# A change to a kernel

A Trainium2 kernel in raw Bass. Each change is traced through the code before it is run; then its result is given, and at the end why.

## The inputs

From the reference program:

~~~python
kernel_name = 'mk_seq_postln_d2_jaxref_r4_7f2bab'
~~~

The reference program's inputs, by name, type and shape:

~~~text
L0_attn_x: float32 [4, 1024, 256]
L0_attn_w_qkv: float32 [768, 256]
L0_attn_w_out: float32 [256, 256]
L0_ffn_W_r: float32 [256, 256]
L0_ffn_W_k: float32 [256, 256]
L0_ffn_W_v: float32 [256, 256]
L0_ffn_mu_r: float32 [256]
L0_ffn_mu_k: float32 [256]
L1_attn_Wq: float32 [256, 256]
L1_attn_bq: float32 [256]
L1_attn_Wk: float32 [256, 256]
L1_attn_bk: float32 [256]
L1_attn_Wv: float32 [256, 256]
L1_attn_bv: float32 [256]
L1_attn_Wo: float32 [256, 256]
L1_attn_bo: float32 [256]
L1_attn_random_features: float32 [16, 64]
L1_ffn_ln1_g: float32 [256]
L1_ffn_ln1_b: float32 [256]
L1_ffn_Wqkv: float32 [256, 768]
L1_ffn_Wproj: float32 [256, 256]
L1_ffn_ln2_g: float32 [256]
L1_ffn_ln2_b: float32 [256]
L1_ffn_Wgate: float32 [256, 8]
L1_ffn_W1: float32 [8, 256, 1024]
L1_ffn_b1: float32 [8, 1024]
L1_ffn_W2: float32 [8, 1024, 256]
L1_ffn_b2: float32 [8, 256]
~~~

## The kernel

This version passes the check below. Parts that the changes do not touch are left out, as marked.

~~~python
from collections import namedtuple
from contextlib import ExitStack
import numpy as np
import concourse.bass as bass
from concourse import mybir
ALU = mybir.AluOpType
ACT = mybir.ActivationFunctionType
AX = mybir.AxisListType
F32 = mybir.dt.float32
BF16 = mybir.dt.bfloat16
U32 = mybir.dt.uint32
P = 128
B, T, D = 4, 1024, 256
NT = T // P
NC = D // P
H, HD = 16, 16
HG = 4
NG = H // HG
WINDOW = 64
HALF = HD // 2
SCALE = HD ** -0.5
SLOTS = 6
KS = SLOTS * HD
KM = KS + 3
WQ = P + WINDOW
E_, F_, TOPK = 8, 1024, 2
# ... lines 27 to 32 left out
BANK = 512
# ... lines 34 to 36 left out
def semaphores(nc, ctx, prefix, names):
    made = {n: ctx.enter_context(nc.semaphore(f"{prefix}_{n}")) for n in names.split()}
    return named(dict(made, all=[h for n, h in made.items() if not n.endswith("_gathered")]))
def zero(pool, sems):
    for x in sems.all:
        pool.sem_clear(x)
def clear(nc, sems):
    with nc.Block() as block:
        @block.gpsimd
        def _(pool):
            zero(pool, sems)
def dve_chain(dve, sem):
    count = [0]
    def link(ins):
        count[0] += 1
# ... lines 52 to 115 stand in the diff
        steps, done, queues = [], set(), {}
        for x in beside(*[x for x in parts if x[0]]):
            queues.setdefault((queue_of.get(x[0], "prep"), x[1]), []).append(x)
            moved = True
            while moved:
                moved = False
                for q in queues.values():
                    while q and done.issuperset(behind(q[0])):
# ... lines 124 to 138 stand in the diff
        self.last_exp = {x[1:3]: self.order[x] for x in steps if x[0] == "exp"}
        self.last_values = {x[1:3]: self.order[x] for x in steps if x[0] == "values"}
        self.first = {}
        for x in steps:
            self.first.setdefault((x[0],) + x[1:3] if x[0] == "exp" else x[:2], x)
    def wait_bank(self, eng, x, s):
# ... lines 145 to 192 stand in the diff
            for x in plan.steps:
                kind, g = x[:2]
                q, n = u.qk[g % 3], order.get(x)
# ... lines 196 to 205 stand in the diff
                    t = x[2]
                    pe.wait_ge(s.added, n + 1)
# ... lines 208 to 214 stand in the diff
                    pe.wait_ge(s.m_parts, g + 1)
# ... lines 216 to 225 stand in the diff
                                  skip_group_check=True)
                        for h in heads:
                            ins = pe.matmul(out[:, h % 2, :], q[0:KS, h, P * t:P * t + P], q[0:KS, HG + h, k0:k0 + w],
# ... lines 229 to 236 left out
                    ins.then_inc(s.max_ready, 1)
                elif kind == "exp":
                    t, (heads, a, e) = x[2:]
                    if t == 0:
# ... lines 241 to 247 stand in the diff
                                  skip_group_check=True)
                        for h in heads:
                            ins = pe.matmul(out[:, h % 2, :], q[0:KM, HG + h, P * t:P * t + P], q[0:KM, h, q0:q0 + w],
                                            start=False, stop=True, skip_group_check=True)
                    else:
                        h, first = heads[0], a == P * t
                        if first:
                            pe.matmul(r[:, 0:P], u.id16[:, :], u.causal_k[:, :], start=True, stop=True,
                                      skip_group_check=True)
                        ins = pe.matmul(r[:, 0:e - a], q[0:KM, HG + h, P * t:P * t + P], q[0:KM, h, a:e],
# ... lines 258 to 277 stand in the diff
                elif kind == "out":
                    pe.wait_ge(s.o_read, g + 1)
                    plan.wait_bank(pe, x, s)
# ... lines 281 to 283 left out
                    ins.then_inc(s.out_ready, 1)
        @block.scalar
        def _(act):
            for x in plan.steps:
                kind, g = x[:2]
                n = order.get(x)
                if kind == "exp":
                    t, (heads, a, e) = x[2:]
                    act.wait_ge(s.exp_ready, n + 1)
# ... lines 293 to 299 stand in the diff
                    else:
                        act.activation(u.probs[t % 2][:, heads[0], a:e], u.psum[:, plan.bank[x], 0:e - a],
                                       ACT.Exp, scale=SCALE).then_inc(s.exp_done, 1)
# ... lines 303 to 309 stand in the diff
                    act.activation(u.split[n % 3][:, 1, :], u.rest[n % 2][:, :], ACT.Copy).then_inc(s.mid_done, 1)
                elif kind == "rows":
                    act.wait_ge(s.rows_ready, g + 1)
                    if g:
# ... lines 314 to 321 stand in the diff
                        act.wait_ge(s.out_ready, 2 * g)
                    act.activation(u.ot_sb[:, :], u.ot[:, :], ACT.Copy).then_inc(s.o_read, 1)
        @block.vector
        def _(dve):
            link = dve_chain(dve, s.chain)
            def rotate(x):
                _, g, t = x
                i = order[x]
                dve.wait_ge(s.pj_ready, i + 1)
                if i >= 2:
                    dve.wait_ge(s.added, i - 1)
                r = u.psum[:, plan.bank[("proj", g, t)], :]
                dve.tensor_tensor(u.product[i % 2][:, :, :, :],
# ... lines 335 to 346 stand in the diff
                    dve.wait_ge(s.rows_ready, g)
                link(dve.tensor_copy(u.mparts[:, 0:32], m))
                link(dve.tensor_tensor(u.mrest[:, :], m, u.mparts[:, 0:32], ALU.subtract))
                link(dve.tensor_copy(u.mparts[:, 32:64], u.mrest[:, :]))
                dve.tensor_tensor(u.mparts[:, 64:96], u.mrest[:, :], u.mparts[:, 32:64], ALU.subtract
                                  ).then_inc(s.m_parts, 1)
                dve.wait_ge(s.m_parts, g + 1)
            for x in plan.steps:
# ... lines 355 to 358 left out
                elif kind == "rest":
                    dve.wait_ge(s.high_done, n + 1)
                    if n >= 2:
                        dve.wait_ge(s.low_done, n - 1)
                    dve.tensor_tensor(u.rest[n % 2][:, :], u.psum[:, 6 + x[3], :], u.split[n % 3][:, 0, :], ALU.subtract
                                      ).then_inc(s.rest_done, 1)
# ... lines 365 to 371 stand in the diff
                        h = heads[0]
                        out = u.mneg[:, h, t:t + 1] if e == P * t + P else u.mhalf[:, h, t - 4:t - 3]
                        ins = dve.tensor_reduce(out, u.psum[:, plan.bank[x], 0:e - a], AX.X, ALU.max, negate=True)
                    ins.then_inc(s.max_read, 1)
                elif kind == "rows":
                    parts_of_maxima(g)
                elif kind == "out":
                    y = x[2]
                    dve.wait_ge(s.out_ready, n + 1)
                    r = u.psum[:, plan.bank[x], :].rearrange("p (t h x) -> p t h x", t=4, h=HG)
                    if n:
# ... lines 383 to 389 stand in the diff
        def _(pool):
            zero(pool, over)
            for x in plan.steps:
# ... lines 393 to 402 stand in the diff
                    ins.then_inc(s.added, 1)
                elif x[0] == "low":
                    pool.wait_ge(s.mid_done, n + 1)
# ... lines 406 to 413 stand in the diff
    cos, sin = np.cos(angle), np.sin(angle)
# ... lines 415 to 433 left out
def sbuf(nc, ctx, made, name, shape, dtype=F32):
    made[name] = ctx.enter_context(nc.sbuf_tensor(f"b_{name}", shape, dtype))
def attention_buffers(nc, ctx, u):
# ... lines 437 to 447 left out
    sbuf(nc, ctx, u, "mhalf", [P, HG, NT - 4])
    sbuf(nc, ctx, u, "mrest", [P, HG * NT])
# ... lines 450 to 457 stand in the diff
            sbuf(nc, ctx, u, f"{name}{i}", shape, dtype)
        u[name] = [u[f"{name}{i}"] for i in range(n)]
    psum = u["psum"]
# ... lines 461 to 463 left out
        ins = dve.bn_stats(u.bn[:, t, :], y[:, t, :])
    return ins
def norm_variance(dve, link, u, s):
    for t in range(NT):
        ins = dve.bn_aggr(u.mv[:, t, :], u.bn[:, t, :])
    link(ins)
    dve.tensor_scalar(u.var[:, :], u.mv[:, :, 1], EPS, None, ALU.add).then_inc(s.var_ready, 1)
# ... lines 471 to 482 left out
        ins = dve.tensor_scalar(out[:, t, :], y[:, t, :], u.mv[:, t, 0:1], u.rstd[:, t:t + 1],
                                ALU.subtract, ALU.mult)
# ... lines 485 to 487 left out
NORM_SEMS = " var_ready ln_done root_ready chain "
def turn_tiles(pe, src, u, s, chunks=range(NC), half_ready=None):
    for h in range(2):
        if half_ready is not None:
            pe.wait_ge(half_ready, h + 1)
        for c in chunks:
            for t in range(4):
                ins = pe.transpose(u.psum[:, 2 * c + h, P * t:P * t + P], src[:, 4 * h + t, P * c:P * c + P], u.id32[:, :])
            ins.then_inc(s.turned, 1)
def take_turned(act, dst, u, s, before, gain=None, offset=None, chunks=range(NC)):
    for h in range(2):
        for n, c in enumerate(chunks):
            act.wait_ge(s.turned, before + len(chunks) * h + n + 1)
            d = dst[:, c, BANK * h:BANK * h + BANK]
            if gain is None:
                act.activation(d, u.psum[:, 2 * c + h, :], ACT.Copy).then_inc(s.taken, 1)
            else:
                act.activation(d, u.psum[:, 2 * c + h, :], ACT.Identity, scale=gain[:, c:c + 1],
                               bias=offset[:, c:c + 1]).then_inc(s.taken, 1)
def pair_product(pe, bank, lhs, rhs, k):
    for t in range(2):
        for c in range(NC):
            ins = pe.matmul(bank[:, D * t:D * t + D], lhs[:, c, P * (2 * k + t):P * (2 * k + t + 1)], rhs[:, c, :],
                            start=(c == 0), stop=(c == NC - 1))
    return ins
# ... lines 513 to 518 left out
def scatter_slots(pool, u, slots_dram, gathered):
    for k in range(TOPK):
        for t in range(NT):
            pool.indirect_dma_start(
# ... lines 523 to 533 stand in the diff
            turn_tiles(pe, u.o, u, s, chunks=(1,))
            for k in range(4):
# ... lines 536 to 539 left out
                pair_product(pe, u.psum[:, 4 + k % 2, :], u.xt, u.wout, k).then_inc(s.pj_ready, 1)
            turn_tiles(pe, u.src, u, s, half_ready=s.x1_ready)
            for k in range(4):
                if k % 2 == 0:
                    pe.wait_ge(s.mix_r, k + 2)
                pair_product(pe, u.psum[:, 4 + k, :], u.xr, u.wr, k).then_inc(s.r_ready, 1)
# ... lines 546 to 559 left out
        def _(act):
# ... lines 561 to 579 left out
        def _(dve):
# ... lines 581 to 590 left out
            def mix(h, out, mu, done):
# ... lines 592 to 607 left out
            for k in range(4):
                arguments(k)
                h, c = divmod(k, NC)
                bank = u.psum[:, 2 * c + h, :]
# ... lines 612 to 626 left out
LIN_SEMS = ("turned taken x3_ready q_ready q_min q_exp q_done k_ready k_add k_min k_exp k_done v_ready v_done kv_ready kvm_done "
            "m_ready m_done a_ready a_done out_ready y_done res_ready") + NORM_SEMS
def linear_attention(nc, u, s, over):
    with nc.Block() as block:
        @block.tensor
        def _(pe):
# ... lines 633 to 668 left out
        def _(act):
# ... lines 670 to 686 left out
        def _(pool):
# ... lines 688 to 691 left out
        def _(dve):
# ... lines 693 to 731 left out
            for k in range(4):
                dve.wait_ge(s.out_ready, k + 1)
                dve.tensor_tensor(pair(u.y, k), u.psum[:, k, :], pair(u.src, k), ALU.add).then_inc(s.y_done, 1)
# ... lines 735 to 739 left out
            link(norm_stats(dve, u.x3, u, range(NT)))
# ... lines 741 to 753 stand in the diff
            sp.wait_ge(s.x4_ready, 1)
# ... lines 755 to 780 stand in the diff
                pe.matmul(out, u.upto[:, :], u.chosen[:, t, :], start=True, stop=False)
                for a in range(t):
                    pe.matmul(out, u.ones16[:, :], u.chosen[:, a, :], start=False, stop=False)
                ins = pe.matmul(out, u.ones16[:, :], u.before[:, :], start=False, stop=True)
# ... lines 785 to 796 stand in the diff
            for k in range(4):
                dve.wait_ge(s.pj_ready, k + 1)
# ... lines 799 to 804 left out
            dve.wait_ge(s.slots_gathered, 16 * TOPK * NT * (b + 1))
# ... lines 806 to 852 left out
        def _(pool):
# ... lines 854 to 868 left out
def experts(nc, u, s, slots_gathered, slots_dram, z_dram, w1_dram, b1_dram, w2_dram, b2_dram, x4_dram):
    weights_in = (s.w0_in, s.w1_in)
    gathered = (s.x0_gathered, s.x1_gathered)
    with nc.Block() as block:
        @block.sync
        def _(sp):
# ... lines 875 to 886 left out
        def _(pool):
# ... lines 888 to 907 left out
        def _(pe):
            def turn(e):
# ... lines 910 to 947 left out
        def _(act):
# ... lines 949 to 968 left out
        def _(dve):
# ... lines 970 to 975 left out
            dve.tensor_copy(u.slot_gates[:, :], u.psum[:, 1, 0:E_ * CT]).then_inc(s.entries_taken, 1)
            dve.wait_ge(s.entries_taken, 2)
            dve.wait_ge(s.consts_in, 32)
            for e in range(E_):
                for q in range(4):
# ... lines 981 to 983 left out
                    dve.tensor_tensor(u.ye[q][:, :, :], u.psum[:, q, :].rearrange("p (t d) -> p t d", t=2),
                                      u.b2b[:, e:e + 1, :].broadcast_to([P, 2, D]), ALU.add).then_inc(s.y_added, 1)
                    dve.wait_ge(s.y_added, 4 * e + q + 1)
                    for t in range(2):
                        column = CT * e + 2 * q + t
# ... lines 989 to 995 stand in the diff
    rows_in = [h for n, h in s._asdict().items() if n.startswith("x")]
    with nc.Block() as block:
        @block.sync
        def _(sp):
            def rows(dram, h):
                return dram[BANK * h:BANK * h + BANK, :].rearrange("(t p) d -> p t d", p=P)
            for h in range(halves):
# ... lines 1003 to 1008 stand in the diff
        @block.scalar
# ... lines 1010 to 1016 stand in the diff
                ins.then_inc(s.out_ready, 1)
            for h in range(halves):
                four = slice(4 * h, 4 * h + 4)
                act.wait_ge(s.var_ready, h + 1)
                act.activation(u.last_ln[:, four], u.last_var[:, four], ACT.Ln).then_inc(s.ln_done, 1)
                act.wait_ge(s.ln_done, h + 1)
                act.activation(u.last_root[:, four], u.last_ln[:, four], ACT.Exp, scale=-0.5).then_inc(s.root_ready, 1)
# ... lines 1024 to 1027 left out
        def _(dve):
            link = dve_chain(dve, s.chain)
            def statistics(h):
# ... lines 1031 to 1037 left out
                dve.tensor_scalar(u.last_var[:, 4 * h:4 * h + 4], u.last_mv[:, 4 * h:4 * h + 4, 1], EPS, None, ALU.add
                                  ).then_inc(s.var_ready, 1)
            def scale(h):
                four = slice(4 * h, 4 * h + 4)
                root, half = u.last_root[:, four], u.scales[:, four]
                dve.wait_ge(s.root_ready, h + 1)
                link(dve.tensor_tensor(half, root, root, ALU.mult))
                link(dve.tensor_tensor(half, half, u.last_var[:, four], ALU.mult))
                link(dve.tensor_scalar(half, half, -0.5, 1.5, ALU.mult, ALU.add))
# ... lines 1047 to 1052 stand in the diff
                scale(h - 1)
            scale(halves - 1)
def lasting_buffers(nc, ctx, u):
    for name, shape, dtype in (
            ("y", [P, NT, D], F32), ("id32", [P, P], F32),
            ("entry", [P, TOPK, NT, 2], U32), ("write_at", [P, TOPK, NT], U32), ("gate", [P, TOPK, NT], F32),
            ("bn", [P, NT, 6], F32), ("mv", [P, NT, 2], F32), ("var", [P, NT], F32), ("lnv", [P, NT], F32),
            ("root", [P, NT], F32), ("nt", [P, NT], F32), ("rstd", [P, NT], F32),
            ("ln2g", [P, NC], F32), ("ln2b", [P, NC], F32)):
        sbuf(nc, ctx, u, name, shape, dtype)
    u["psum"] = ctx.enter_context(nc.psum_tensor("b_psum", [P, 8, BANK], F32))
def layer_buffers(nc, ctx, u):
# ... lines 1065 to 1072 left out
    for name in "bk bv bo".split():
        sbuf(nc, ctx, u, name, [P, D])
# ... lines 1075 to 1083 stand in the diff
            ("expert", [P, TOPK, NT], F32), ("is_it", [P, TOPK, NT, E_], F32), ("pick", [P, TOPK, NT, E_], F32),
            ("place", [P, TOPK, NT], F32), ("keep", [P, TOPK, NT], F32),
# ... lines 1086 to 1088 left out
    def part(i, j):
# ... lines 1090 to 1093 left out
    u["x1t"] = flat[:, 0:NC * (T + 1)].rearrange("p (c t) -> p c t", c=NC)
# ... lines 1095 to 1100 stand in the diff
def set_up(nc, ctx, made, a, slots_dram, z_dram, x4_dram, later):
    u = named(made)
    loaded = ctx.enter_context(nc.semaphore("weights_in"))
    s = semaphores(nc, ctx, "first", "turned taken")
# ... lines 1105 to 1111 left out
    with nc.Block() as block:
        @block.sync
        def _(sp):
# ... lines 1115 to 1129 left out
        def _(dve):
# ... lines 1131 to 1136 left out
            for i, t in enumerate(bf16_tables):
                part = tables[:, sum(width[:i]):sum(width[:i + 1])]
# ... lines 1139 to 1146 left out
        def _(pool):
# ... lines 1148 to 1150 left out
        def _(pe):
            pe.wait_ge(loaded, 16 * (count + 3))
# ... lines 1153 to 1155 left out
        def _(act):
            take_turned(act, u.xt, u, s, 0)
def two_layers(nc, a, out):
# ... lines 1159 to 1165 stand in the diff
        att = semaphores(nc, ctx, "att", ATT_SEMS)
        mix = semaphores(nc, ctx, "mix", POST0_SEMS)
        lin = semaphores(nc, ctx, "lin", LIN_SEMS)
        rt = semaphores(nc, ctx, "route", ROUTE_SEMS)
        moe = semaphores(nc, ctx, "moe", MOE_SEMS)
        last = semaphores(nc, ctx, "last", LAST_SEMS)
        nc.scalar.preload_act_table_set("natural_log_exp_and_others")
        with ExitStack() as layer:
            made = dict(lasting)
            attention_buffers(nc, layer, made)
            layer_buffers(nc, layer, made)
# ... lines 1177 to 1188 stand in the diff
                sbuf(nc, layer, made, f"w1{i}", [P, NC, F_])
                sbuf(nc, layer, made, f"w2{i}", [P, NF, D])
# ... lines 1191 to 1205 left out
            sbuf(nc, layer, made, "last_mv", [P, B * NT, 2])
            for name in "last_var last_ln last_root scales shifts".split():
# ... lines 1208 to 1213 stand in the diff
    from concourse.bass_utils import run_bass_kernel_spmd as run
    x = {k: np.asarray(v) for k, v in inputs.items()}
    def rows(w):
        return np.ascontiguousarray(w.reshape(NC, P, -1).transpose(1, 0, 2))
    def cols(v):
# ... lines 1219 to 1246 left out
~~~

## The check

Each version is built for the chip and then run in the instruction-level simulator with its race detector on. The run must end, and the outputs must be finite and agree with the reference within bounds. A version can fail by a data race, a semaphore race, a deadlock, NaN or inf, wrong values, a read of memory that it has not written, or a refusal by the build. The simulator fills memory that was never written with NaN and refuses most reads of bytes that still belong to an earlier tile.

## Change 1, to the kernel above

~~~diff
--- before.py
+++ after.py
@@ -52,64 +52,76 @@
         ins.then_inc(sem, 1)
         dve.wait_ge(sem, count[0])
     return link
-Timing = namedtuple("Timing", "prep maxima out")
-WINDOWED = Timing(prep=((-1.6, -0.7), (-0.45, 0.45)), maxima=((-0.6, -0.02), (0.05, 0.85), (-0.1, 0.85)), out=0.454)
-CAUSAL = Timing(prep=((-1.6, -0.8), (-0.5, 0.3)), maxima=((-0.7, -0.06), (0.0, 0.812), (-0.2, 0.812)), out=0.524)
+Timing = namedtuple("Timing", "maxima out")
+WINDOWED = Timing(maxima=((-0.6, -0.02), (0.05, 0.85), (-0.1, 0.85)), out=0.454)
+CAUSAL = Timing(maxima=((-0.7, -0.06), (0.0, 0.812), (-0.2, 0.812)), out=0.524)
+PREP = ((-1.6, -0.75), (-0.3, 0.5), (2.05, 2.7), (4.02, 4.5))
+FETCH = (1.2, 1.6)
 class Script:
     RING = 4
     def __init__(self, windowed):
-        def pieces(t, keys):
-            if windowed:
+        groups = len(windowed)
+        def pieces(g, t, keys):
+            if windowed[g]:
                 return [((2 * j, 2 * j + 1), 0, 0) for j in range(2)]
             first, last = (0, P * t + P) if keys else (P * t, T)
             cuts = [first] + [c for c in (BANK,) if first < c < last] + [last]
             return [((h,), a, e) for h in range(HG) for a, e in zip(cuts[:-1], cuts[1:])]
-        time = WINDOWED if windowed else CAUSAL
+        def time(g):
+            return WINDOWED if windowed[g] else CAUSAL
         def prep(j):
             out = []
-            for t in range(NT + 1):
+            for t in range(NT + 2):
                 if t < NT:
                     out += [("proj", j, t), ("rotate", j, t), ("add", j, t)]
-                if t:
-                    out.append(("turn", j, t - 1))
-                if t in (4, 8):
-                    y = t // 4 - 1
-                    for kind in ("high", "rest", "mid", "low", "keep"):
-                        out += [(kind, j, y, a) for a in range(2)]
+                if t >= 2:
+                    out.append(("turn", j, t - 2))
+                if t in (5, 9):
+                    for kind in ("high", "rest", "mid", "low"):
+                        out += [(kind, j, (t - 5) // 4, a) for a in range(2)]
             return out
         def maxima(g):
-            return [("max", g, t, x) for t in range(NT) for x in pieces(t, True)] + [("rows", g)] if g < NG else []
+            return [("max", g, t, x) for t in range(NT) for x in pieces(g, t, True)] + [("rows", g)] if g < groups else []
         def exps(g):
             out = []
             for t in range(NT):
-                mine = [("exp", g, t, x) for x in pieces(t, False)]
+                mine = [("exp", g, t, x) for x in pieces(g, t, False)]
                 out += beside((mine, 0, 1), (values(g, t - 1), 0, 1)) if t else mine
             return out + values(g, NT - 1) + [("collect", g)]
         def values(g, t):
-            end = min(T, P * t + WQ) if windowed else T
+            end = min(T, P * t + WQ) if windowed[g] else T
             cuts = [P * t] + [c for c in (BANK,) if P * t < c < end] + [end]
             return [("values", g, t, x) for x in zip(cuts[:-1], cuts[1:])]
         def beside(*lists):
             at = [(start + (i + 1) * (end - start) / len(x), n, i)
                   for n, (x, start, end) in enumerate(lists) for i in range(len(x))]
             return [lists[n][0][i] for _, n, i in sorted(at)]
-        parts = [(prep(j), *time.prep[j]) for j in range(2)] + [(maxima(0), *time.maxima[0])]
-        for g in range(NG):
-            start, end = time.maxima[min(g + 1, 2)]
-            at = 1 if g == 3 else time.prep[g // 2][0]
+        parts = [(prep(j), *PREP[j]) for j in range(groups // 2)] + [(maxima(0), *time(0).maxima[0])]
+        for g in range(groups):
+            start, end = time(min(g + 1, groups - 1)).maxima[min(g + 1, 2)]
+            at = max(PREP[g // 2][1], g - 2)
             parts += [(exps(g), g, g + 1), (maxima(g + 1), g + start, g + end),
                       ([("load", g, 0), ("load", g, 1)], at, at),
-                      ([("out", g, 0), ("out", g, 1)], g + 1, g + 1 + time.out)]
+                      ([("out", g, 0), ("out", g, 1)], g + 1, g + 1 + time(g).out)]
+        if groups > NG:
+            parts.append(([("fetch", 0, y, c) for y in range(2) for c in range(NC)], *FETCH))
+        for n in range(groups // NG):
+            parts.append(([("back", n, 0), ("back", n, 1)], NG * n + 3.2, NG * n + 3.6))
         queue_of = {"exp": "exps", "values": "exps", "collect": "exps", "max": "maxima", "rows": "maxima", "out": "out",
-                    "load": "load"}
+                    "load": "load", "fetch": "fetch", "back": "back"}
         def behind(x):
             kind, g = x[:2]
             if kind == "max":
                 return [("load", g, x[2] // 4)] + ([("rows", g - 1)] if g else [])
             if kind == "proj" and g and x[2] == 0:
-                return [("turn", g - 1, NT - 1)]
+                return ([("turn", g - 1, NT - 1)]
+                        + ([("fetch", 0, 1, NC - 1), ("collect", 2 * g - 3)] if 2 * g >= NG else []))
+            if kind == "fetch":
+                return [("proj", 1, NT - 1)]
+            if kind == "back":
+                return [("out", NG * g + 1, 1), ("proj", groups // 2 - 1 if windowed[NG * g] else 1, NT - 1)]
             if kind == "load":
-                return [("keep", g // 2, x[2], 1)] + ([("collect", g - 3)] if g >= 3 else [])
+                return [("low", g // 2, x[2], 1)] + ([("collect", g - 3)] if g >= 3 else [])
             if kind == "exp":
                 return [("rows", g)] + ([("collect", g - 1)] if g else [])
             return [("collect", g)] if kind == "out" else []
@@ -124,15 +136,13 @@
                         done.add(q[0])
                         steps.append(q.pop(0))
                         moved = True
-        at = steps.index(("out", NG - 1, 0))
-        steps[at:at] = [("back", 0), ("back", 1)]
         self.steps = steps
         self.order, self.bank, self.after = {}, {}, {}
         count, ring = {}, []
         for x in steps:
             kind = x[0]
             self.order[x] = count[kind] = count.get(kind, -1) + 1
-            if kind in ("max", "exp", "out", "proj", "rows"):
+            if kind in ("max", "exp", "out", "proj", "rows", "fetch", "back"):
                 self.bank[x] = len(ring) % self.RING
                 self.after[x] = ring[-self.RING] if len(ring) >= self.RING else None
                 ring.append(x)
@@ -145,48 +155,61 @@
         y = self.after[x]
         if y is not None:
             eng.wait_ge({"max": s.max_read, "exp": s.exp_done, "out": s.out_read, "proj": s.pj_read,
-                         "rows": s.rows_read}[y[0]], self.order[y] + 1)
-def attention(nc, u, s, over, windowed, later, qk_dram):
+                         "rows": s.rows_read, "fetch": s.fetched, "back": s.back_read}[y[0]], self.order[y] + 1)
+def attention(nc, u, s, over, windowed, later, qk_dram, next_x=None):
     plan = Script(windowed)
     order = plan.order
-    w_sb = u.wqkv0 if windowed else u.wqkv1
+    groups = len(windowed)
+    last_turn = 8 * (groups // 2)
     def rows_bank(x):
         return u.psum[:, plan.bank[x], :].bitcast(BF16)[0:KS, 0:P]
     def heads_in_bank(x, w):
         return u.psum[:, plan.bank[x], 0:2 * WQ].rearrange("p (h w) -> p h w", h=2)[:, :, 0:w]
-    loaded = ((s.g0a_in, s.g0b_in), (s.g1a_in, s.g1b_in), (s.g2a_in, s.g2b_in), (s.g3a_in, s.g3b_in))
+    loaded = [h for n, h in s._asdict().items() if n.startswith("load")]
     kept = (s.kept0, s.kept1, s.kept2)
-    def load_slots(sp, g, y):
-        cols = slice(BANK * y, BANK * y + BANK)
-        for a, slots in ((0, ((0, 0), (1, 0), (2, 0), (3, 1), (4, 1), (5, 2))),
-                         (1, ((0, 0), (1, 1), (2, 2), (3, 0), (4, 1), (5, 0)))):
-            for slot, part in slots:
-                sp.dma_start(u.qk[g % 3][HD * slot:HD * slot + HD, HG * a:HG * a + HG, cols],
-                             qk_dram[a, part, HG * HD * g:HG * HD * (g + 1), cols].rearrange("(h d) t -> d h t", d=HD)
-                             ).then_inc(loaded[g][y], 16)
+    slots_of = (((0, 1, 2), (3, 4), (5,)), ((0, 3, 5), (1, 4), (2,)))
+    def o_of(g):
+        return u.o if windowed[g] else u.y
+    def keep_part(sp, x, part):
+        _, j, y, a = x
+        m = order[x]
+        for slot in slots_of[a][part]:
+            sp.dma_start(qk_dram[j // 2, a, 2 * HG * (j % 2):2 * HG * (j % 2) + 2 * HG, HD * slot:HD * slot + HD,
+                                 BANK * y:BANK * y + BANK],
+                         u.split[m % 3][:, part, :]).then_inc(kept[m % 3], 16)
     with nc.Block() as block:
         @block.sync
         def _(sp):
+            if next_x is not None:
+                sp.dma_start(u.src[:, :, :], next_x.rearrange("o (t p) d -> p (o t) d", p=P)).then_inc(s.src_in, 16)
             for x in plan.steps:
                 kind, g = x[:2]
-                if kind == "keep":
-                    m = order[x]
-                    sp.wait_ge(s.low_done, m + 1)
-                    sp.dma_start(qk_dram[x[3], :, P * g:P * g + P, BANK * x[2]:BANK * x[2] + BANK].rearrange("s f t -> f s t"),
-                                 u.split[m % 3][:, :, :]).then_inc(kept[m % 3], 16)
+                if kind == "high":
+                    sp.wait_ge(s.high_done, order[x] + 1)
+                    keep_part(sp, x, 0)
+                elif kind == "mid":
+                    sp.wait_ge(s.mid_done, order[x] + 1)
+                    keep_part(sp, x, 1)
+                elif kind == "low":
+                    sp.wait_ge(s.low_done, order[x] + 1)
+                    keep_part(sp, x, 2)
                 elif kind == "load":
+                    y = x[2]
                     for a in range(2):
-                        m = order[("keep", g // 2, x[2], a)]
-                        sp.wait_ge(kept[m % 3], 16 * (m // 3 + 1))
+                        m = order[("low", g // 2, y, a)]
+                        sp.wait_ge(kept[m % 3], 16 * SLOTS * (m // 3 + 1))
                     if g >= 3:
                         sp.wait_ge(s.exp_done, plan.last_exp[(g - 3, NT - 1)] + 1)
-                    load_slots(sp, g, x[2])
+                    for a in range(2):
+                        sp.dma_start(u.qk[g % 3][0:KS, HG * a:HG * a + HG, BANK * y:BANK * y + BANK],
+                                     qk_dram[g // NG, a, HG * (g % NG):HG * (g % NG) + HG, :, BANK * y:BANK * y + BANK]
+                                     .rearrange("h r t -> r h t")).then_inc(loaded[2 * g + y], 16)
                 elif kind == "rows":
                     sp.wait_ge(s.rows_read, g + 1)
                     for j in range(3):
                         sp.dma_start(u.qk[g % 3][KS + j:KS + j + 1, 0:HG, :].rearrange("o h (t q) -> o (h t) q", q=P),
                                      u.mrow[32 * j:32 * j + 32, :]).then_inc(s.m_rows, 16)
-            sp.wait_ge(s.m_rows, 48 * NG)
+            sp.wait_ge(s.m_rows, 48 * groups)
             sp.wait_ge(later, 16 * len(LATER_WEIGHTS))
         @block.tensor
         def _(pe):
@@ -196,10 +219,12 @@
                 if kind == "proj":
                     t = x[2]
                     plan.wait_bank(pe, x, s)
+                    if g == 2 and t == 0:
+                        pe.wait_ge(s.fetched, 4)
                     for c in range(NC):
                         ins = pe.matmul(u.psum[:, plan.bank[x], 0:384].rearrange("p (a g y) -> p a g y", a=3, g=2),
                                         u.xt[:, c, P * t:P * t + P],
-                                        w_sb[:, c, 2 * g:2 * g + 2, :].rearrange("p g (a y) -> p a g y", a=3),
+                                        (u.wqkv0 if windowed[2 * g] else u.wqkv1)[:, c, 2 * (g % 2):2 * (g % 2) + 2, :].rearrange("p g (a y) -> p a g y", a=3),
                                         start=(c == 0), stop=(c == NC - 1))
                     ins.then_inc(s.pj_ready, 1)
                 elif kind == "turn":
@@ -208,7 +233,7 @@
                     if n >= 4 and t % 4 == 0:
                         pe.wait_ge(s.rest_done, n // 2)
                     for a in range(2):
-                        ins = pe.transpose(u.psum[:, 6 + a, P * (t % 4):P * (t % 4) + P], u.rot[n % 2][:, a, :], u.id32[:, :])
+                        ins = pe.transpose(u.psum[:, 6 + a, P * (t % 4):P * (t % 4) + P], u.rot[n % 3][:, a, :], u.id32[:, :])
                     ins.then_inc(s.turned, 1)
                 elif kind == "rows":
                     plan.wait_bank(pe, x, s)
@@ -216,10 +241,10 @@
                     pe.transpose(rows_bank(x), u.mparts[:, :], u.id16[:, :]).then_inc(s.rows_ready, 1)
                 elif kind == "max":
                     t, (heads, a, e) = x[2:]
-                    pe.wait_ge(loaded[g][t // 4], 16 * 2 * SLOTS)
+                    pe.wait_ge(loaded[2 * g + t // 4], 32)
                     plan.wait_bank(pe, x, s)
                     r = u.psum[:, plan.bank[x], :]
-                    if windowed:
+                    if windowed[g]:
                         k0, w = max(0, P * t - WINDOW), min(WQ, P * t + P)
                         out = heads_in_bank(x, w)
                         pe.matmul(out, u.id16[:, :], u.mask_q[:, :, WQ - w:WQ], start=True, stop=True,
@@ -241,7 +266,7 @@
                         pe.wait_ge(s.m_rows, 48 * (g + 1))
                     plan.wait_bank(pe, x, s)
                     r = u.psum[:, plan.bank[x], :]
-                    if windowed:
+                    if windowed[g]:
                         q0, w = P * t, min(WQ, T - P * t)
                         out = heads_in_bank(x, w)
                         pe.matmul(out, u.id16[:, :], u.mask_k[:, :, 0:w], start=True, stop=True,
@@ -258,20 +283,29 @@
                                         start=not first, stop=True, skip_group_check=True)
                     ins.then_inc(s.exp_ready, 1)
                 elif kind == "back":
-                    pe.wait_ge(s.out_read, order[("out", NG // 2 - 1, 1)] + 1)
-                    pe.wait_ge(s.rest_done, 8)
+                    pe.wait_ge(s.out_read, order[("out", NG * g + 1, 1)] + 1)
+                    plan.wait_bank(pe, x, s)
                     for t in range(4):
-                        ins = pe.transpose(u.psum[:, 6 + g, P * t:P * t + P], u.o[:, 4 * g + t, 0:P], u.id32[:, :])
+                        ins = pe.transpose(u.psum[:, plan.bank[x], P * t:P * t + P], o_of(NG * g)[:, 4 * x[2] + t, 0:P],
+                                           u.id32[:, :])
                     ins.then_inc(s.back_ready, 1)
+                elif kind == "fetch":
+                    pe.wait_ge(s.src_in, 16)
+                    plan.wait_bank(pe, x, s)
+                    y, c = x[2:]
+                    for t in range(4):
+                        ins = pe.transpose(u.psum[:, plan.bank[x], P * t:P * t + P], u.src[:, 4 * y + t, P * c:P * c + P],
+                                           u.id32[:, :])
+                    ins.then_inc(s.turned_back, 1)
                 elif kind == "values":
                     t, (a, e) = x[2:]
                     pe.wait_ge(s.exp_done, plan.last_exp[(g, t)] + 1)
                     if t == 0 and g:
                         pe.wait_ge(s.o_read, g)
-                    first = a in (0, BANK) and (t == 0 or a > P * t) if windowed else t == 0
-                    shift = P * t if windowed else 0
+                    first = a in (0, BANK) and (t == 0 or a > P * t) if windowed[g] else t == 0
+                    shift = P * t if windowed[g] else 0
                     for h in range(HG):
-                        ins = pe.matmul(u.ot[32 * h:32 * h + 32, a:e], u.v[:, g, t, (HD + 1) * h:(HD + 1) * h + 32],
+                        ins = pe.matmul(u.ot[32 * h:32 * h + 32, a:e], u.v[:, g % NG, t, (HD + 1) * h:(HD + 1) * h + 32],
                                         u.probs[t % 2][:, h, a - shift:e - shift], start=first, stop=True,
                                         tile_position=(0, 32 * h), skip_group_check=True)
                     ins.then_inc(s.pv_done, 1)
@@ -293,7 +327,7 @@
                     if plan.first[x[:3]] == x and NT * g + t >= 2:
                         back = divmod(NT * g + t - 2, NT)
                         act.wait_ge(s.pv_done, plan.last_values[back] + 1)
-                    if windowed:
+                    if windowed[g]:
                         w = min(WQ, T - P * t)
                         act.activation(u.probs[t % 2][:, heads[0]:heads[0] + 2, 0:w], heads_in_bank(x, w),
                                        ACT.Exp, scale=SCALE).then_inc(s.exp_done, 1)
@@ -303,7 +337,7 @@
                 elif kind == "high":
                     act.wait_ge(s.turned, 8 * g + 4 * x[2] + 4)
                     if n >= 3:
-                        act.wait_ge(kept[n % 3], 16 * (n // 3))
+                        act.wait_ge(kept[n % 3], 16 * SLOTS * (n // 3))
                     act.activation(u.split[n % 3][:, 0, :], u.psum[:, 6 + x[3], :], ACT.Copy).then_inc(s.high_done, 1)
                 elif kind == "mid":
                     act.wait_ge(s.rest_done, n + 1)
@@ -314,8 +348,20 @@
                         act.wait_ge(s.m_rows, 48 * g)
                     act.activation(u.mrow[0:KS, :], rows_bank(x), ACT.Copy).then_inc(s.rows_read, 1)
                 elif kind == "back":
-                    act.wait_ge(s.back_ready, g + 1)
-                    act.activation(u.xt[:, 0, BANK * g:BANK * g + BANK], u.psum[:, 6 + g, :], ACT.Copy)
+                    act.wait_ge(s.back_ready, n + 1)
+                    if windowed[NG * g]:
+                        act.wait_ge(s.pj_ready, last_turn)
+                        out = u.xt[:, 0, :]
+                    else:
+                        out = u.back[:, :]
+                    act.activation(out[:, BANK * x[2]:BANK * x[2] + BANK], u.psum[:, plan.bank[x], :], ACT.Copy
+                                   ).then_inc(s.back_read, 1)
+                elif kind == "fetch":
+                    y, c = x[2:]
+                    act.wait_ge(s.turned_back, n + 1)
+                    act.wait_ge(s.pj_ready, 2 * NT)
+                    act.activation(u.xt[:, c, BANK * y:BANK * y + BANK], u.psum[:, plan.bank[x], :], ACT.Copy
+                                   ).then_inc(s.fetched, 1)
                 elif kind == "collect":
                     act.wait_ge(s.pv_done, plan.last_values[(g, NT - 1)] + 1)
                     if g:
@@ -335,12 +381,14 @@
                                   r[:, 0:256].rearrange("p (a y) -> p a y", a=4).unsqueeze(1).broadcast_to([P, 2, 4, 64]),
                                   u.cossin[:, :, t, :].unsqueeze(2).broadcast_to([P, 2, 4, 64]), ALU.mult
                                   ).then_inc(s.product_done, 1)
-                dve.tensor_copy(u.v[:, 2 * g:2 * g + 2, t, 0:HG * (HD + 1)].rearrange("p g (h d) -> p g h d", h=HG)[:, :, :, 0:HD],
+                if 2 * g >= NG:
+                    dve.wait_ge(s.pv_done, plan.last_values[(2 * g - 3, NT - 1)] + 1)
+                dve.tensor_copy(u.v[:, 2 * (g % 2):2 * (g % 2) + 2, t, 0:HG * (HD + 1)].rearrange("p g (h d) -> p g h d", h=HG)[:, :, :, 0:HD],
                                 r[:, 256:384].rearrange("p (g h d) -> p g h d", g=2, h=HG)).then_inc(s.pj_read, 1)
             def parts_of_maxima(g):
                 dve.wait_ge(s.max_read, max(order[y] for y in plan.steps if y[:2] == ("max", g)) + 1)
                 m = u.mneg[:, :, :]
-                if not windowed:
+                if not windowed[g]:
                     link(dve.tensor_tensor(m[:, :, 4:NT], m[:, :, 4:NT], u.mhalf[:, :, :], ALU.min))
                 m = m.rearrange("p h t -> p (h t)")
                 if g:
@@ -365,7 +413,7 @@
                 elif kind == "max":
                     t, (heads, a, e) = x[2:]
                     dve.wait_ge(s.max_ready, n + 1)
-                    if windowed:
+                    if windowed[g]:
                         ins = dve.tensor_reduce(u.mneg[:, heads[0]:heads[0] + 2, t], heads_in_bank(x, min(WQ, P * t + P)),
                                                 AX.X, ALU.max, negate=True)
                     else:
@@ -383,7 +431,7 @@
                         dve.wait_ge(s.out_read, n)
                     link(dve.reciprocal(u.rden[:, :, :], r[:, :, :, HD]))
                     dve.tensor_tensor(
-                        u.o[:, 4 * y:4 * y + 4, HG * HD * g:HG * HD * (g + 1)].rearrange("p t (h d) -> p t h d", h=HG),
+                        o_of(g)[:, 4 * y:4 * y + 4, HG * HD * (g % NG):HG * HD * (g % NG + 1)].rearrange("p t (h d) -> p t h d", h=HG),
                         r[:, :, :, 0:HD], u.rden[:, :, :].unsqueeze(3).broadcast_to([P, 4, HG, HD]),
                         ALU.mult).then_inc(s.out_read, 1)
         @block.gpsimd
@@ -393,10 +441,10 @@
                 n = order.get(x)
                 if x[0] == "add":
                     pool.wait_ge(s.product_done, n + 1)
-                    if n >= 2:
-                        pool.wait_ge(s.turned, n - 1)
+                    if n >= 3:
+                        pool.wait_ge(s.turned, n - 2)
                     straight, crossed = (u.product[n % 2][:, y, :, :].rearrange("p a (h d) -> p (a h) d", d=HD) for y in range(2))
-                    out = u.rot[n % 2][:, :, :].rearrange("p a (h d) -> p (a h) d", d=HD)
+                    out = u.rot[n % 3][:, :, :].rearrange("p a (h d) -> p (a h) d", d=HD)
                     for y in range(2):
                         ins = pool.tensor_tensor(out[:, :, HALF * y:HALF * y + HALF], straight[:, :, HALF * y:HALF * y + HALF],
                                                  crossed[:, :, HALF * (1 - y):HALF * (1 - y) + HALF], ALU.add)
@@ -406,8 +454,8 @@
                     pool.tensor_tensor(u.split[n % 3][:, 2, :], u.rest[n % 2][:, :], u.split[n % 3][:, 1, :], ALU.subtract
                                        ).then_inc(s.low_done, 1)
 ATT_SEMS = ("back_ready pj_ready pj_read product_done added turned high_done rest_done mid_done low_done kept0 kept1 kept2 "
-            "g0a_in g0b_in g1a_in g1b_in g2a_in g2b_in g3a_in g3b_in rows_ready rows_read "
-            "max_ready max_read m_parts m_rows exp_ready exp_done pv_done o_read out_ready out_read chain")
+            "src_in turned_back fetched back_read rows_ready rows_read "
+            "max_ready max_read m_parts m_rows exp_ready exp_done pv_done o_read out_ready out_read chain " + " ".join(f"load{n}_in" for n in range(4 * NG)))
 def constants():
     inv = 1.0 / 10000.0 ** (np.arange(0, HD, 2, dtype=np.float32) / HD)
     angle = (np.arange(T, dtype=np.float32)[:, None] * inv.astype(np.float32)).astype(np.float32)
@@ -450,8 +498,9 @@
     sbuf(nc, ctx, u, "mparts", [P, KS], BF16)
     sbuf(nc, ctx, u, "mrow", [P, P], BF16)
     sbuf(nc, ctx, u, "ot_sb", [P, T])
+    sbuf(nc, ctx, u, "back", [P, T])
     sbuf(nc, ctx, u, "rden", [P, 4, HG])
-    for name, shape, dtype, n in (("product", [P, 2, 4, HG * HD], F32, 2), ("rot", [P, 2, P], F32, 2),
+    for name, shape, dtype, n in (("product", [P, 2, 4, HG * HD], F32, 2), ("rot", [P, 2, P], F32, 3),
                                   ("rest", [P, BANK], F32, 2), ("split", [P, 3, BANK], BF16, 3),
                                   ("qk", [P, 2 * HG, T], BF16, 3), ("probs", [P, HG, T], F32, 2)):
         for i in range(n):
@@ -523,11 +572,12 @@
                 out=slots_dram, out_offset=bass.IndirectOffsetOnAxis(ap=u.write_at[:, k, t:t + 1], axis=0),
                 in_=u.entry[:, k, t, :], in_offset=None, bounds_check=E_ * CAP - 1, oob_is_err=False
             ).then_inc(gathered, 16)
-def mixing(nc, u, s, over, slots_dram, slots_gathered):
+def mixing(nc, u, s, over, also_over, slots_dram, slots_gathered):
     with nc.Block() as block:
         @block.gpsimd
         def _(pool):
             zero(pool, over)
+            zero(pool, also_over)
             scatter_slots(pool, u, slots_dram, slots_gathered)
         @block.tensor
         def _(pe):
@@ -741,13 +791,11 @@
             norm_variance(dve, link, u, s)
             norm_apply(dve, link, u.x3, u.src, u, s, 1, half_ready=s.x3_ready)
 ROUTE_SEMS = ("turned taken pj_ready y_done x4_ready z_ready z_out lg_ready shifted exp_done mask_ready pos_ready "
-              "src_in slots_gathered") + NORM_SEMS
-def route(nc, b, u, s, over, x_dram, z_dram, x4_dram):
+              "slots_gathered") + NORM_SEMS
+def route(nc, b, u, s, over, z_dram, x4_dram):
     with nc.Block() as block:
         @block.sync
         def _(sp):
-            sp.dma_start(u.src[:, :, :], x_dram[bass.ds((b + 1) % B, 1), :, :].rearrange("o (t p) d -> p (o t) d", p=P)
-                         ).then_inc(s.src_in, 16)
             sp.wait_ge(s.z_ready, 2)
             sp.dma_start(z_dram[bass.ds(b * T, T), :].rearrange("(t p) d -> p t d", p=P), u.z[:, :, :]
                          ).then_inc(s.z_out, 16)
@@ -755,26 +803,27 @@
             sp.dma_start(x4_dram[bass.ds(b * T, T), :].rearrange("(t p) d -> p t d", p=P), u.x3[:, :, :]
                          ).then_inc(s.z_out, 16)
             sp.wait_ge(s.z_out, 32)
-            sp.wait_ge(s.src_in, 16)
         @block.tensor
         def _(pe):
-            turn_tiles(pe, u.o, u, s, chunks=(1,))
+            turn_tiles(pe, u.y, u, s, chunks=(1,))
             for k in range(4):
                 if k % 2 == 0:
                     pe.wait_ge(s.taken, k // 2 + 1)
                 if k >= 2:
                     pe.wait_ge(s.y_done, k - 1)
-                pair_product(pe, u.psum[:, 4 + k % 2, :], u.xt, u.wproj, k).then_inc(s.pj_ready, 1)
+                for t in range(2):
+                    for c, left in ((0, u.back), (1, u.xtr[:, 1, :])):
+                        ins = pe.matmul(u.psum[:, 4 + k % 2, D * t:D * t + D], left[:, P * (2 * k + t):P * (2 * k + t + 1)],
+                                        u.wproj[:, c, :], start=(c == 0), stop=(c == NC - 1))
+                ins.then_inc(s.pj_ready, 1)
             turn_tiles(pe, u.z, u, s, half_ready=s.z_ready)
             for t in range(NT):
                 if t % 4 == 0:
                     pe.wait_ge(s.taken, 2 + t // 2 + 2)
                 for c in range(NC):
-                    ins = pe.matmul(u.psum[:, 6, E_ * t:E_ * t + E_], u.xt[:, c, P * t:P * t + P], u.wgate[:, c, :],
+                    ins = pe.matmul(u.psum[:, 6, E_ * t:E_ * t + E_], u.xtr[:, c, P * t:P * t + P], u.wgate[:, c, :],
                                     start=(c == 0), stop=(c == NC - 1))
             ins.then_inc(s.lg_ready, 1)
-            pe.wait_ge(s.src_in, 16)
-            turn_tiles(pe, u.src, u, s)
             pe.wait_ge(s.mask_ready, 1)
             for t in range(NT):
                 out = u.psum[:, 7, E_ * t:E_ * t + E_]
@@ -785,12 +834,11 @@
             ins.then_inc(s.pos_ready, 1)
         @block.scalar
         def _(act):
-            take_turned(act, u.xt, u, s, 0, chunks=(1,))
+            take_turned(act, u.xtr, u, s, 0, chunks=(1,))
             norm_root(act, u, s, 0)
-            take_turned(act, u.xt, u, s, 2, u.ln2g, u.ln2b)
+            take_turned(act, u.xtr, u, s, 2, u.ln2g, u.ln2b)
             act.wait_ge(s.shifted, 1)
             act.activation(u.gexp[:, :, :], u.gexp[:, :, :], ACT.Exp).then_inc(s.exp_done, 1)
-            take_turned(act, u.xt, u, s, 6)
         @block.vector
         def _(dve):
             link = dve_chain(dve, s.chain)
@@ -989,7 +1037,7 @@
                         ins = dve.tensor_scalar(u.ye[q][:, t, :], u.ye[q][:, t, :], u.slot_gates[:, column:column + 1],
                                                 None, ALU.mult)
                     ins.then_inc(s.y_done, 1)
-LAST_SEMS = ("var_ready ln_done root_ready scale_ready out_ready out_done chain "
+LAST_SEMS = ("var_ready ln_done root_ready scale_ready out_ready other_ready out_done chain "
              + " ".join(f"x{h}_in" for h in range(2 * B)))
 def last_norm(nc, u, s, x4_dram, out_dram):
     halves = 2 * B
@@ -1003,6 +1051,7 @@
                 sp.dma_start(u.rows[:, 4 * h:4 * h + 4, :], rows(x4_dram, h)).then_inc(rows_in[h], 16)
             for h in range(halves):
                 sp.wait_ge(s.out_ready, h + 1)
+                sp.wait_ge(s.other_ready, h + 1)
                 sp.dma_start(rows(out_dram.rearrange("b t d -> (b t) d"), h), u.rows[:, 4 * h:4 * h + 4, :]
                              ).then_inc(s.out_done, 16)
             sp.wait_ge(s.out_done, 16 * halves)
@@ -1010,7 +1059,7 @@
         def _(act):
             def apply(h):
                 act.wait_ge(s.scale_ready, h + 1)
-                for t in range(4):
+                for t in range(2):
                     i = 4 * h + t
                     ins = act.activation(u.rows[:, i, :], u.rows[:, i, :], ACT.Identity, scale=u.scales[:, i:i + 1],
                                          bias=u.shifts[:, i:i + 1])
@@ -1047,6 +1096,10 @@
                 link(dve.tensor_tensor(half, half, root, ALU.mult))
                 dve.scalar_tensor_tensor(u.shifts[:, four], u.last_mv[:, four, 0], -1.0, half, ALU.mult, ALU.mult
                                          ).then_inc(s.scale_ready, 1)
+                for i in range(4 * h + 2, 4 * h + 4):
+                    ins = dve.tensor_scalar(u.rows[:, i, :], u.rows[:, i, :], u.last_mv[:, i, 0:1], u.scales[:, i:i + 1],
+                                            ALU.subtract, ALU.mult)
+                ins.then_inc(s.other_ready, 1)
             statistics(0)
             for h in range(1, halves):
                 statistics(h)
@@ -1075,9 +1128,6 @@
     sbuf(nc, ctx, u, "rft", [64, P])
     sbuf(nc, ctx, u, "blocks", [P, P])
     sbuf(nc, ctx, u, "bg", [P, P])
-    sbuf(nc, ctx, u, "kvm", [P, NC, P])
-    sbuf(nc, ctx, u, "mt", [P, NC, P])
-    sbuf(nc, ctx, u, "am", [P, NC, D])
     sbuf(nc, ctx, u, "x3", [P, NT, D])
     for name, shape, dtype in (
             ("lg", [P, NT, E_], F32), ("top", [P, NT, 8], F32), ("topi", [P, NT, 8], U32), ("gexp", [P, NT, E_], F32),
@@ -1095,6 +1145,10 @@
     u["xk"], u["xr"] = part(1, 0), part(1, 1)
     u["r"] = u["o"]
     u["dx"] = u["xt"]
+    spare = u["qk"][1][:, :, :].rearrange("p h t -> p (h t)").bitcast(F32)
+    u["am"] = spare[:, 0:NC * D].rearrange("p (c d) -> p c d", c=NC)
+    u["kvm"], u["mt"] = (spare[:, n * NC * P:(n + 1) * NC * P].rearrange("p (c x) -> p c x", c=NC) for n in (2, 3))
+    u["xtr"] = u["qk"][0][:, :, :].rearrange("p h t -> p (h t)").bitcast(F32)[:, 0:NC * T].rearrange("p (c t) -> p c t", c=NC)
     u["z"] = tiles(part(0, 0))
     u["qexp"], u["phq"], u["kx"] = part(0, 0), part(0, 1), tiles(part(1, 0))
 LATER_WEIGHTS = "wout wr wk0 wv0 wq1 wk1 wv1 wo1 wproj wqkv1".split()
@@ -1159,7 +1213,7 @@
     slots_dram = nc.dram_tensor("slots", (E_ * CAP, 2), U32, kind="Internal").ap()
     z_dram = nc.dram_tensor("normed", (N + P, D), F32, kind="Internal").ap()
     x4_dram = nc.dram_tensor("before_last_norm", (N + P, D), F32, kind="Internal").ap()
-    qk_dram = nc.dram_tensor("parts_of_qk", (2, 3, D, T), BF16, kind="Internal").ap()
+    qk_dram = nc.dram_tensor("parts_of_qk", (2, 2, H, KS, T), BF16, kind="Internal").ap()
     with ExitStack() as ctx:
         lasting = {}
         lasting_buffers(nc, ctx, lasting)
@@ -1177,12 +1231,16 @@
             later = ctx.enter_context(nc.semaphore("later_weights_in"))
             set_up(nc, ctx, made, a, slots_dram, z_dram, x4_dram, later)
             u = named(made)
-            with nc.Fori(0, B) as b:
-                attention(nc, u, att, rt, True, later, qk_dram)
-                mixing(nc, u, mix, att, slots_dram, rt.slots_gathered)
+            attention(nc, u, att, rt, (True,) * NG, later, qk_dram)
+            with nc.Fori(0, B - 1) as b:
+                mixing(nc, u, mix, att, rt, slots_dram, rt.slots_gathered)
                 linear_attention(nc, u, lin, mix)
-                attention(nc, u, att, lin, False, later, qk_dram)
-                route(nc, b, u, rt, att, a["x"], z_dram, x4_dram)
+                attention(nc, u, att, lin, (False,) * NG + (True,) * NG, later, qk_dram, a["x"][bass.ds(b + 1, 1), :, :])
+                route(nc, b, u, rt, att, z_dram, x4_dram)
+            mixing(nc, u, mix, att, rt, slots_dram, rt.slots_gathered)
+            linear_attention(nc, u, lin, mix)
+            attention(nc, u, att, lin, (False,) * NG, later, qk_dram)
+            route(nc, B - 1, u, rt, att, z_dram, x4_dram)
         with ExitStack() as layer:
             made = dict(lasting)
             for i in range(2):
@@ -1208,6 +1266,7 @@
                 sbuf(nc, layer, made, name, [P, B * NT])
             u = named(made)
             experts(nc, u, moe, rt.slots_gathered, slots_dram, z_dram, a["W1"], a["b1"], a["W2"], a["b2"], x4_dram)
+            nc.scalar.preload_act_table_set("natural_log_exp_and_others")
             last_norm(nc, u, last, x4_dram, out)
 def kernel(**inputs):
     import concourse.bacc as bacc
~~~

### Trace

1. Hunks in order.
- Timing/Script: `windowed` becomes a tuple per group. `turn` lags `proj` by two, `keep` is gone, and `fetch` and `back` join the four-bank ring.
- Attention SP: `keep_part` issues six DMAs per (j, y, a). Loads become two per half. `u.src` is loaded here.
- PE/ACT: weights by group, `rot` ring of 3, `fetch` into `u.xt`, `back` into `u.xt` or `u.back`.
- DVE/Pool: a wait before `u.v` is rewritten; output goes to `u.o` or `u.y`.
- Semaphores: 16 `load*_in`, plus `src_in`, `turned_back`, `fetched`, `back_read`.
- Mixing clears two sets. Route uses `u.y`, `u.back`, `u.xtr`. Last norm is split between ACT and DVE.
- `am`, `kvm`, `mt`, `xtr` alias `qk`. `qk_dram` is reshaped. The loop is rotated.

2. Do steps drop out of the plan or form a cycle? For eight groups, `proj(2,0)` is behind `turn(1,7)`, `fetch(0,1,1)` and `collect(1)`. `fetch` is behind `proj(1,7)`. `load(4,0)` is behind `low(2,0,1)` and `collect(1)`. `proj(3,0)` is behind `turn(2,7)` and `collect(3)`. `back(1,0)` is behind `out(5,1)` and `proj(3,7)`. Everything points backwards, so every queue empties. With four windowed groups, `back(0,0)` is behind `out(1,1)` and `proj(1,7)`, which also exist.

3. The prep pipeline. The loop runs t = 0..9. Turn 3 is emitted at t=5, just before the high/rest/mid/low of half 0; turn 7 at t=9 before half 1. Turn 4 (t=6) waits `rest_done` >= 2, so banks 6 and 7 have been read. Add n waits `turned` >= n-2, meaning turn n-3 has finished with `rot[n%3]`. For n=3 that is turn 0, emitted at t=2, before add 3. At n=8 it is turn 5, emitted at t=7 of the previous prep. No wait points forwards.

4. Does `kept` admit a wait met by the wrong increments? Part 0 sends slots (0,1,2) or (0,3,5), part 1 two slots, part 2 one: 3+2+1 = 6 DMAs, or 96. ACT's high for n=3 waits `16 * SLOTS * (n // 3)` = 96, so no DMA of m=3 exists before all six of m=0 have landed. Load waits 96*(m//3+1): m=0 gives 96, m=15 gives 576 on `kept0`. The Trainium skill warns that DMAs sharing a semaphore can fill each other's count; here all six must land for the full value, so no partial total passes.

5. Are bytes placed correctly? `split` holds 128 features = 8 heads of 16. The destination is `[8,16,512]` at heads `8*(j%2)`, row `HD*slot`, traversed head, d, time: the source's order. The old slot tables (0,0,0,1,1,2) and (0,1,2,0,1,0) match `slots_of`. The shapes are `[8,16,512]` against `[128,512]`. Could the builder refuse unequal ranks? The surviving rows DMA has `[1,32,128]` against `[32,128]`, so ranks may differ, there by a unit dimension. No printed line settles 8x16 against 128; this stays a small build risk. The source takes its partitions from dim 0, as the skill requires. The load is `[96,4,512]` on both sides.

6. Loads. Each half receives two DMAs on its own semaphore, `loaded[2 * g + y]`, awaited at 32; g=7,y=1 is index 15 of 16. Group 3 overwrites `qk[0]` only after the last exp of group 0. `qk_dram[g // NG]` separates the two halves of the eight-group call.

7. `u.src` and `u.xt`. The DMA of the next rows starts after linear attention's block. The old route overwrote `src` at its own start, so nothing after that point needed the older contents; the printed attention code has no other use of `src`. PE waits `src_in` 16 before transposing. ACT waits `pj_ready` >= 16 before writing `xt`, so causal projections have read it. Projection 2 waits `fetched` >= 4, with exactly 2*2 fetches. `back(1,y)` overwrites chunk 0 only after `pj_ready` >= 32, all four preps. In a four-group windowed call the value is 16, also all of them.

8. Ring banks. `fetch` and `back` both pass `plan.wait_bank`, and a successor waits `fetched` or `back_read` at order+1. These increments sit on the ACT reads themselves, so a reused bank is not written while ACT reads it. Banks 4 and 5 keep `ot`; 6 and 7 keep only turns.

9. `u.v` reuse. Prep 2 rewrites groups 0,1 after `pv_done` of group 1's last values; prep 3 rewrites 2,3 after group 3's. Later values read them only behind rest, low, load, max and exp; rest follows the `v` copy on DVE's strict FIFO. Weights are `wqkv1` for j=0,1 and `wqkv0` for j=2,3.

10. Do aliases destroy lasting data? One `qk` buffer is 16384 bytes per partition. `xtr` takes floats 0..2047, bytes 0..8191, which are slots 0..3. The slots 4..7 used as keys with rows 96..98 stay intact. `am` is floats 0..511, `kvm` 512..767, `mt` 768..1023: disjoint. The next loads refill rows 0..95 and the maxima DMAs refill rows 96..98 of slots 0..3 before exp. Whether setup prefilled `kvm` or `mt` is in omitted lines.

11. Route. The chunk 1 transposes of `u.y` are all issued before the products, and route's y writes follow `pj_ready`. PE completes matmuls in program order, so these reads precede the overwrite. Chunk 0 comes from `u.back`, chunk 1 from `xtr[:,1]` after `taken`. The later write of `xtr` for z follows `turned`, which follows the products. Is `u.y` needed as a residual across the causal attention? The addition lines are omitted; printed code shows y only as a sum destination in linear attention and `x3` as a value kept into route. `u.xt` chunk 0, `u.o` and `u.src` survive the printed route lines.

12. Loop and clears. First attention clears rt; mixing clears att and rt; linear clears mix; attention clears lin; route clears att. Each set is thus zero when reused, and the blocks separate the clear from its users. `slots_gathered` is excluded by its suffix; mixing number b+1 brings it to 256*(b+1), matching route's wait for b = 0..3. The last route takes integer 3, and the printed expressions accept it.

13. Last norm. DVE has waited through `link` for the final `scales`, and the new operations touch tiles 4h+2 and 4h+3 while ACT touches 4h and 4h+1. SP waits both `out_ready` and `other_ready`. (x - mean)*scale equals ACT's scale*x + shift. Two fp32 pointer scalars share a dtype, as the skill asks.

14. Space: `back` adds 4096 bytes, `rot` 1024; `kvm`, `mt`, `am` remove 1024+1024+2048. Net growth is 1024 bytes; the full total cannot be formed. ATT semaphores rise from 34 to 46.

15. No printed line yields a failure. The riskiest new access is the fetch overwriting `u.xt` inside attention, closed by `act.wait_ge(s.pj_ready, 2 * NT)` and `pe.wait_ge(s.fetched, 4)`. Remaining doubt lies in the unequal-rank keep DMA and the omitted uses of `u.y`. The forecast is a pass.

Verdict before the run: it passes the check (chance of passing: 77 in 100).

### Result

The version passed the check. It also gave the right result on a Trainium2 chip.

## Why change 1 passed

A near version deadlocked:

~~~text
DeadlockException: Deadlock detected!
simulate(): machine quiescent with 35 timeline(s) still parked — deadlock:
  core 0 I-170: parked on SemWait { wait: SyncWait { sync_type: semaphore, id: 106, ant_name: Some("att_high_done"), wait_mode: sem_ge_imm, wait_value: Some(3), wait_reg: None }, receive_overhead_ns: 0 }
  core 0 I-288: parked on SemWait { wait: SyncWait { sync_type: semaphore, id: 107, ant_name: Some("att_rest_done"), wait_mode: sem_ge_imm, wait_value: Some(2), wait_reg: None }, receive_overhead_ns: 29 }
[cut]
~~~

From that version to this one:

~~~diff
--- before.py
+++ after.py
@@ -79,5 +79,5 @@
                 if t in (5, 9):
                     for kind in ("high", "rest", "mid", "low"):
-                        out += [(kind, j, t // 5 - 1, a) for a in range(2)]
+                        out += [(kind, j, (t - 5) // 4, a) for a in range(2)]
             return out
         def maxima(g):
~~~

Delaying `turn` by two tiles moves the split points to `if t in (5, 9)`, so the half index must be evaluated anew at those trips. `(t - 5) // 4` gives 0 and 1.

The near version's `t // 5 - 1` gives 0 both times. By the code, each step tuple of half 0 then occurs twice, and `self.order[x] = count[kind]` keeps only the later number: for j=0, a=0 it is 2 instead of 0.

ACT issues the first `high`, so `high_done` reaches 1. The second `high` has number 3 and first waits `kept[0]` >= 96, which only SP's DMAs could raise; SP's first `high` step itself waits `high_done` >= 3, so that second `high` never issues. The first `rest` waits `dve.wait_ge(s.high_done, n + 1)`, which is 3. That matches the printed `att_high_done` wait of 3. I-170 waits for that value, as do both this DVE wait and SP's first `high` step. I-288, on `att_rest_done` at 2, is likely PE's `pe.wait_ge(s.rest_done, n // 2)` at n=4.

The planner would suffer too: `load` of half 1 is behind `("low", g // 2, 1, 1)`, which would not exist, so that load and everything behind it would drop out.

In this version the tuples are unique. Turns 3 and 7 precede halves 0 and 1, and all four steps of a half precede the next half's turn.

The trace in hindsight. Step 3 decided it: turn 3 comes at t=5, turn 7 at t=9, and turn 4 waits `rest_done` >= 2 after half 0. It wrote "half 0" and "half 1" without evaluating `(t - 5) // 4`, and step 2 said "every queue empties" without testing that the `low` tuples of half 1 exist. That index was the fragile place; step 15 ranked the fetch into `u.xt` as riskiest instead. The pass settles step 5's doubt about the unequal-rank DMA, and that the omitted uses of `u.y` do not spoil the checked result. Steps 10 and 11 left omitted lines open; step 8's "Banks 4 and 5 keep `ot`" rested on an unprinted definition. The separate chip result was also right.

To carry over. When a change shifts the trip numbers at which a planned stage is emitted, evaluate its index expression at each of those trips and check that every step tuple is unique, since order numbers and dependencies are looked up by tuple.
